# A change to a kernel

A Trainium2 kernel in Tile for eight cores. Each change is traced through the code before it is run; then its result is given, and at the end why.

## The inputs

From the reference program:

~~~python
kernel_name = 'mk_adaln_d1_jaxref_r8_25ebad'
~~~

The reference program's inputs, by name, type and shape, before any split over the cores:

~~~text
L0_attn_hidden_states: bfloat16 [8, 256, 256]
L0_attn_Wq: bfloat16 [256, 256]
L0_attn_Wk: bfloat16 [64, 256]
L0_attn_Wv: bfloat16 [64, 256]
L0_attn_Wo: bfloat16 [256, 256]
L0_ffn_gate_w: bfloat16 [16, 256]
L0_ffn_expert_bias: bfloat16 [16]
L0_ffn_w1: bfloat16 [16, 256, 176]
L0_ffn_w2: bfloat16 [16, 176, 256]
L0_ffn_w3: bfloat16 [16, 256, 176]
L0_ffn_sw1: bfloat16 [256, 352]
L0_ffn_sw2: bfloat16 [352, 256]
L0_ffn_sw3: bfloat16 [256, 352]
L0_c: bfloat16 [8, 256]
L0_wmod: bfloat16 [256, 1536]
~~~

## The kernel

This version passes the check below.

~~~python
import numpy as np
import ml_dtypes
import concourse.bass as bass
from concourse import mybir
from concourse.libnrt import PhysicalAddress, get_dma_mask_from_physical, logical_to_physical_core_id
BF = mybir.dt.bfloat16
F32 = mybir.dt.float32
AF = mybir.ActivationFunctionType
OP = mybir.AluOpType
AX = mybir.AxisListType
EIGHT = ("core_a", "core_b", "hbm")
def input_shard_spec():
    return {
        "L0_attn_hidden_states": (EIGHT, None, None),
        "L0_c": (EIGHT, None),
    }
def _rope_tables():
    inv = (1.0 / np.float32(1000000.0) ** (np.arange(0, 32, 2, dtype=np.float32) / np.float32(32))).astype(np.float32)
    fr = np.arange(256, dtype=np.float32)[:, None] * inv[None, :]
    cos = np.concatenate([np.cos(fr), np.cos(fr)], 1)
    sin = np.concatenate([-np.sin(fr), np.sin(fr)], 1)
    t = np.stack([cos, sin], 1).astype(np.float32)
    return np.ascontiguousarray(t.reshape(2, 128, 2, 32).transpose(1, 0, 2, 3).reshape(128, 128)).astype(ml_dtypes.bfloat16)
NEG = -30000.0
C_ID, C_MA, C_MB, C_B20, C_B21, C_L, C_F = range(7)
def _consts():
    c = np.zeros((128, 7, 128), np.float32)
    c[:, C_ID] = np.eye(128)
    r = np.arange(128) % 64
    w = np.arange(128)
    c[:, C_MA] = np.where(w[None] <= r[:, None], 0.0, NEG)
    c[:, C_MB] = np.where((w[None] >= r[:, None] + 1) & (w[None] <= r[:, None] + 64), 0.0, NEG)
    t = np.arange(128)
    b20 = np.zeros((128, 128))
    b20[t[64:], t[64:] - 64] = 1
    b20[:64, 0] = 1
    b21 = np.zeros((128, 128))
    b21[t[:64], t[:64] + 64] = 1
    b21[64:, 0] = 1
    c[:, C_B20] = b20
    c[:, C_B21] = b21
    c[:, C_L, 127] = 1
    c[:, C_F, 0] = 1
    return c.reshape(128, 7 * 128).astype(ml_dtypes.bfloat16)
def kernel(tc, ins, outs):
    nc = tc.nc
    out = outs[0]
    x_d = ins["L0_attn_hidden_states"]
    c_d = ins["L0_c"]
    V, S, G, T, SP = nc.vector, nc.scalar, nc.gpsimd, nc.tensor, nc.sync
    const_d = nc.inline_tensor(_consts(), name="k_consts")
    rope_d = nc.inline_tensor(_rope_tables(), name="k_rope")
    with tc.sbuf_pool(name="sb", bufs=1) as sb, tc.psum_pool(name="ps", bufs=1) as pp:
        def bank(n, shape, dt=F32, name="bank"):
            return pp.tile(shape, dt, tag=f"b{n}", name=name)
        def t(shape, dt, name):
            return sb.tile(shape, dt, name=name, tag=name)
        with tc.manual_schedule(engines={ET.PE, ET.Activation, ET.DVE, ET.Pool, ET.SP}):
            _body(tc, nc, ins, out, t, bank, sb, const_d, rope_d)
ET = mybir.EngineType
def _body(tc, nc, ins, out, t, bank, sb, const_d, rope_d):
    x_d = ins["L0_attn_hidden_states"]
    c_d = ins["L0_c"]
    V, S, G, T, SP = nc.vector, nc.scalar, nc.gpsimd, nc.tensor, nc.sync
    S.preload_act_table_set("exp_and_others")
    cT = t([128, 2], BF, "cT")
    G.dma_start(out=cT[:], in_=c_d[0].rearrange("(p j) -> p j", p=128))
    wz = t([128, 512], BF, "wz")
    V.memset(wz[:], 0.0)
    x = t([128, 2, 256], BF, "x")
    SP.dma_start(out=x[:], in_=x_d[0].rearrange("(t p) f -> p t f", p=128))
    wq = t([128, 2, 256], BF, "wq")
    S.dma_start(out=wq[:], in_=ins["L0_attn_Wq"][:, :].rearrange("(t p) f -> p t f", p=128))
    wmod = t([128, 2, 1536], BF, "wmod")
    wmod_v = ins["L0_wmod"][:, :].rearrange("(p j) f -> p j f", p=128)
    SP.dma_start(out=wmod[:, :, 0:512], in_=wmod_v[:, :, 0:512])
    wkv = t([128, 256], BF, "wkv")
    S.dma_start(out=wkv[0:64, :], in_=ins["L0_attn_Wk"][:, :])
    SP.dma_start(out=wkv[64:128, :], in_=ins["L0_attn_Wv"][:, :])
    rope = t([128, 2, 2, 32], BF, "rope")
    SP.dma_start(out=rope[:], in_=rope_d[:, :].rearrange("p (a b c) -> p a b c", a=2, b=2))
    idt = t([128, 128], BF, "idt")
    idn = idt[:]
    G.memset(idn, 0.0)
    G.affine_select(out=idn, in_=idn, compare_op=OP.not_equal, fill=1.0, base=0, pattern=[[-1, 128]], channel_multiplier=1)
    cen = t([128, 128], BF, "cen")
    G.tensor_copy(cen[:], idn)
    for p0 in (64, 96):
        G.tensor_scalar(cen[p0:p0 + 32, p0:p0 + 32], idt[p0:p0 + 32, p0:p0 + 32], -1.0 / 32, None, OP.add)
    con = t([128, 7, 128], BF, "con")
    SP.dma_start(out=con[:], in_=const_d[:, :].rearrange("p (a b) -> p a b", a=7))
    SP.dma_start(out=wmod[:, :, 512:1536], in_=wmod_v[:, :, 512:1536])
    wo = t([128, 2, 256], BF, "wo")
    SP.dma_start(out=wo[:], in_=ins["L0_attn_Wo"][:, :].rearrange("(t p) f -> p t f", p=128))
    gw = t([16, 256], BF, "gw")
    SP.dma_start(out=gw[:], in_=ins["L0_ffn_gate_w"][:, :])
    eb = t([128, 16], BF, "eb")
    SP.dma_start(out=eb[:], in_=ins["L0_ffn_expert_bias"][:].unsqueeze(0).to_broadcast([128, 16]))
    sw13 = t([128, 2, 2, 384], BF, "sw13")
    G.memset(sw13[:, :, :, 352:384], 0.0)
    SP.dma_start(out=sw13[:, 0, :, 0:352], in_=ins["L0_ffn_sw1"][:, :].rearrange("(j p) f -> p j f", p=128))
    SP.dma_start(out=sw13[:, 1, :, 0:352], in_=ins["L0_ffn_sw3"][:, :].rearrange("(j p) f -> p j f", p=128))
    w13 = t([128, 2, 2, 16, 176], BF, "w13")
    for m, nm_ in ((0, "L0_ffn_w1"), (1, "L0_ffn_w3")):
        v = ins[nm_][:, :, :].rearrange("e (j p) i -> j p e i", p=128)
        for j in range(2):
            SP.dma_start(out=w13[:, m, j], in_=v[j])
    sw2 = t([128, 3, 256], BF, "sw2")
    SP.dma_start(out=sw2[:, 0:2], in_=ins["L0_ffn_sw2"][0:256, :].rearrange("(t p) d -> p t d", p=128))
    SP.dma_start(out=sw2[0:96, 2], in_=ins["L0_ffn_sw2"][256:352, :])
    w2 = t([128, 22, 256], BF, "w2")
    w2v = ins["L0_ffn_w2"][:, :, :].rearrange("e i d -> (e i) d").rearrange("(p t) d -> p t d", p=128)
    SP.dma_start(out=w2[:], in_=w2v)
    vn = t([128, 2, 2, 33], BF, "vn")
    g3 = t([128, 25, 256], BF, "g3")
    cmp = t([128, 2, 4, 4], F32, "cmp")
    mhalf = t([128, 1], F32, "mhalf")
    G.memset(mhalf[:], -0.5)
    st = t([128, 2, 6], F32, "st")
    mv = t([128, 2, 2], F32, "mv")
    ve = t([128, 2], F32, "ve")
    rs = t([128, 2], F32, "rs")
    std = t([128, 2], BF, "std")
    xc = t([128, 2, 256], BF, "xc")
    th = t([128, 2], F32, "th")
    S.activation(th[:], cT[:], AF.Tanh, scale=0.5)
    ch = t([128, 2], F32, "ch")
    scf = t([128, 2], F32, "scf")
    sc = t([128, 3, 2], BF, "sc")
    res = t([128, 2, 2], F32, "res")
    for tt in range(2):
        V.bn_stats(st[:, tt], x[:, tt])
    V.tensor_scalar(ch[:], cT[:], 0.5, None, OP.mult)
    V.scalar_tensor_tensor(scf[:], th[:], 1.0, ch[:], OP.add, OP.mult)
    for tt in range(2):
        V.bn_aggr(mv[:, tt], st[:, tt])
    V.tensor_copy(sc[:, 0], scf[:])
    for tt in range(2):
        V.tensor_scalar(xc[:, tt], x[:, tt], mv[:, tt, 0:1], None, OP.subtract)
    G.tensor_scalar(ve[:], mv[:, :, 1], 1e-5, None, OP.add)
    G.tensor_tensor(rs[:], ve[:], mhalf[:, 0:1].to_broadcast([128, 2]), OP.pow)
    G.tensor_tensor(std[:], ve[:], rs[:], OP.mult)
    G.tensor_tensor(res[:, 0], scf[:], sc[:, 0], OP.subtract)
    G.tensor_copy(sc[:, 1], res[:, 0])
    G.tensor_tensor(res[:, 1], res[:, 0], sc[:, 1], OP.subtract)
    G.tensor_copy(sc[:, 2], res[:, 1])
    rsq = t([128, 2], F32, "rsq")
    G.tensor_tensor(rsq[:], rs[:], rs[:], OP.mult)
    G.memset(vn[:, :, :, 32:33], 1.0)
    ind = t([128, 4], BF, "ind")
    G.memset(ind[:], 0.0)
    for h in range(4):
        G.memset(ind[32 * h:32 * h + 32, h:h + 1], 1.0)
    wqkvT = t([128, 2, 384], BF, "wqkvT")
    warm_ps = bank(3, [128, 512], name="warm_ps")
    def warm0(n):
        for _ in range(n):
            T.matmul(warm_ps[:], wz[:, 0:128], wz[:], start=True, stop=True)
    warm0(5)
    wps = bank(1, [128, 2, 256], BF, name="wT_ps")
    wps2 = bank(6, [128, 2, 128], name="wT2_ps")
    for j in range(2):
        for ot in range(2):
            T.transpose(wps[:, j, ot * 128:(ot + 1) * 128], wq[:, ot, j * 128:(j + 1) * 128], idn)
    S.copy(wqkvT[:, :, 0:256], wps[:])
    S.preload_act_table_set("sqrt_and_others")
    warm0(1)
    hps = []
    def xtrans(tt):
        ps = [bank(n, [128, 128], BF, name="hT_ps") for n in ((2, 7), (3, 5))[tt]]
        hps.append(ps)
        for j in range(2):
            T.transpose(ps[j][:], xc[:, tt, j * 128:(j + 1) * 128], idn)
    mps = bank(0, [128, 512], name="mod_ps")
    for n in (2, 3, 0, 1):
        for k in range(2):
            T.matmul(mps[:, n:n + 1], wmod[:, k, n * 128:(n + 1) * 128], sc[:, 0, k:k + 1], start=(k == 0), stop=(k == 1))
    xtrans(0)
    for j in range(2):
        T.matmul(wps2[:, j], wkv[:, j * 128:(j + 1) * 128], cen[:], start=True, stop=True)
    xtrans(1)
    sab = t([128, 2], BF, "sab")
    ca1 = t([128, 2], F32, "ca1")
    V.tensor_scalar(ca1[:], mps[:, 2:4], 1.0, None, OP.add)
    V.tensor_copy(sab[:], mps[:, 0:2])
    hT = t([128, 2, 256], BF, "hT")
    for tt in range(2):
        for j in range(2):
            V.tensor_scalar(hT[:, j, tt * 128:(tt + 1) * 128], hps[tt][j][:], ca1[:, j:j + 1], None, OP.mult)
        if tt == 0:
            V.tensor_copy(wqkvT[:, :, 256:384], wps2[:])
    for z in range(2):
        T.matmul(mps[0:1, 128 + z * 128: 256 + z * 128], std[:, z:z + 1], idn, start=True, stop=True, skip_group_check=True)
    stdr = t([1, 256], BF, "stdr")
    S.copy(stdr[:], mps[0:1, 128:384])
    bps = [bank(1, [1, 256], name="bias_ps"), bank(6, [1, 128], name="bias2_ps")]
    biasr = t([1, 384], BF, "biasr")
    for z, (lo, hi) in enumerate(((0, 256), (256, 384))):
        for j in range(2):
            T.matmul(bps[z][:], sab[:, j:j + 1], wqkvT[:, j, lo:hi], start=(j == 0), stop=(j == 1))
    V.tensor_copy(biasr[:, 0:256], bps[0][:])
    S.copy(biasr[:, 256:384], bps[1][:])
    qps = []
    for tt in range(2):
        qps.append(bank(4 + tt, [128, 384], name="qkv_ps"))
    def qkv(tt, j):
        T.matmul(qps[tt][:], hT[:, j, tt * 128:(tt + 1) * 128], wqkvT[:, j], start=(j == 0), stop=False)
    def shift(tt):
        T.matmul(qps[tt][:], stdr[:, tt * 128:(tt + 1) * 128], biasr[:], start=False, stop=True)
    qkv(0, 0)
    qkv(0, 1)
    qkv(1, 0)
    shift(0)
    qkv(1, 1)
    shift(1)
    qcp = []
    def qkvc(tt, gs=(0, 1, 2)):
        if 0 in gs:
            qcp.append(bank(2 + tt, [128, 3, 128], name="qkvc_ps"))
        ps = qcp[tt]
        for g in gs:
            for j in range(2):
                T.matmul(ps[:, g], wqkvT[:, j, g * 128:(g + 1) * 128], hT[:, j, tt * 128:(tt + 1) * 128], start=(j == 0), stop=False)
            T.matmul(ps[:, g], biasr[:, g * 128:(g + 1) * 128], stdr[:, tt * 128:(tt + 1) * 128], start=False, stop=True)
    sqT = t([128, 2, 3, 128], BF, "sqT")
    s2p = [bank((7, 1)[tt], [128, 12], name="s2_ps") for tt in range(2)]
    def square(tt):
        S.activation(sqT[:, tt], qcp[tt][:], AF.Square)
    def s2mm(tt):
        for g in range(3):
            T.matmul(s2p[tt][:, 4 * g:4 * g + 4], sqT[:, tt, g], ind[:], start=True, stop=True)
    qf = t([128, 2, 12, 32], BF, "qf")
    for tt in range(2):
        S.activation(qf[:, tt].rearrange("p h d -> p (h d)"), qps[tt][:], AF.Identity, scale=rs[:, tt:tt + 1])
    qkvc(0)
    square(0)
    qkvc(1, (0, 1))
    s2mm(0)
    qkvc(1, (2,))
    m23 = bank(6, [128, 16], name="mod2_ps")
    m2 = m23[:, 0:12].rearrange("p (j n) -> p j n", j=4)
    m3 = m23[:, 12:16]
    for j in range(4):
        for k in range(2):
            base = (512, 640, 1280, 1408)[j]
            T.matmul(m2[:, j], wmod[:, k, base: base + 128], sc[:, :, k], start=(k == 0), stop=(k == 1))
    for n in range(4):
        for k in range(2):
            base = 768 + n * 128
            T.matmul(m3[:, n:n + 1], wmod[:, k, base: base + 128], sc[:, 0, k:k + 1], start=(k == 0), stop=(k == 1))
    gas = t([128, 4], F32, "gas")
    gaf = t([128, 6], F32, "gaf")
    gb = t([128, 2, 256], F32, "gb")
    def floor_mag(eng, dst, g, shape, name):
        ab = t(shape, F32, name + "_ab")
        sn = t(shape, F32, name + "_sn")
        eng.tensor_scalar(ab[:], g[:], 0.25, -0.25, OP.max, OP.add)
        eng.tensor_scalar(sn[:], g[:], -0.25, None, OP.min)
        eng.tensor_tensor(ab[:], ab[:], sn[:], OP.add)
        eng.tensor_scalar(sn[:], g[:], 0.0, 0.5, OP.is_ge, OP.mult)
        eng.tensor_tensor(dst, ab[:], sn[:], OP.add)
    sps = [None] * 4
    def masks(i):
        sp = sps[i] = bank(i, [128, 4, 128], name="s_ps")
        T.matmul(sp[:, 1:4], idn, con[:, C_MB].unsqueeze(1).to_broadcast([128, 3, 128]), start=True, stop=False, skip_group_check=True)
        T.matmul(sp[:, 0], idn, con[:, C_MA], start=False, stop=False, skip_group_check=True)
    masks(0)
    masks(2)
    ra = t([128, 2, 10, 32], BF, "ra")
    rb = t([128, 2, 10, 32], BF, "rb")
    rr = t([128, 2, 10, 32], BF, "rr")
    s1 = t([128, 2, 10], F32, "s1")
    mq = t([128, 2, 12], F32, "mq")
    G.memset(mq[:], 0.0)
    eps6 = t([128, 1], F32, "eps6")
    G.memset(eps6[:], 1e-6)
    sdq = t([128, 2, 12], F32, "sdq")
    var = t([128, 2, 12], F32, "var")
    rq = t([128, 2, 12], F32, "rq")
    nb = t([128, 2, 2], F32, "nb")
    qs = t([128, 2, 4, 128], BF, "qs")
    qkT = t([128, 4, 256], BF, "qkT")
    dga = t([128, 6, 128], BF, "dga")
    ones = t([128, 128], BF, "ones")
    G.memset(ones[:], 1.0)
    def rope_mul(eng, tt, a, e):
        n = e - a
        eng.tensor_tensor(ra[:, tt, a:e], qf[:, tt, a:e], rope[:, tt, 0].unsqueeze(1).to_broadcast([128, n, 32]), OP.mult)
        for z in range(2):
            eng.tensor_tensor(rb[:, tt, a:e, z * 16:(z + 1) * 16], qf[:, tt, a:e, (1 - z) * 16:(2 - z) * 16],
                              rope[:, tt, 1, z * 16:(z + 1) * 16].unsqueeze(1).to_broadcast([128, n, 16]), OP.mult)
    def rope_add(eng, tt, a, e):
        eng.tensor_tensor(rr[:, tt, a:e], ra[:, tt, a:e], rb[:, tt, a:e], OP.add)
    def stats(tt):
        V.tensor_reduce(s1[:, tt], rr[:, tt], AX.X, OP.add)
    def stats2(tt):
        V.scalar_tensor_tensor(mq[:, tt, 0:10], s1[:, tt], 1.0 / 32, s1[:, tt], OP.mult, OP.mult)
    def stats3(tt):
        V.scalar_tensor_tensor(var[:, tt], s2p[tt][:], rsq[:, tt:tt + 1], mq[:, tt], OP.mult, OP.subtract)
        S.activation(sdq[:, tt], var[:, tt], AF.Sqrt, bias=eps6[:], scale=1.0 / 32)
    def stats4(tt):
        V.reciprocal(rq[:, tt], sdq[:, tt])
    def qnorm(tt):
        V.tensor_tensor(qs[:, tt, 0:2].rearrange("p a (h d) -> p (a h) d", d=32), rr[:, tt, 0:8],
                        rq[:, tt, 0:8].unsqueeze(2).to_broadcast([128, 8, 32]), OP.mult)
    def knorm(tt, heads=(0, 1)):
        for a in heads:
            V.tensor_scalar(qs[:, tt, 2 + a].rearrange("p (r d) -> p r d", d=32), rr[:, tt, 8 + a].unsqueeze(1).to_broadcast([128, 4, 32]),
                            rq[:, tt, 8 + a:9 + a], nb[:, tt, a:a + 1], OP.mult, OP.add)
    qTp = {}
    def qktrans(tt):
        qTp[tt] = [bank(4 + tt, [128, 2, 128], BF, name="qkT_ps"), bank((7, 6)[tt], [128, 2, 128], BF, name="kT_ps")]
        for a in (0, 1, 3, 2):
            T.transpose(qTp[tt][a // 2][:, a % 2], qs[:, tt, a], idn)
    def qkcopy(tt):
        for lo, hi in ((0, 2), (2, 4)):
            (V.tensor_copy, S.copy)[tt](qkT[:, lo:hi, tt * 128:(tt + 1) * 128], qTp[tt][lo // 2][:])
    woT = [t([128, 256], BF, f"woT{j}") for j in range(2)]
    vw_ps = bank(7, [128, 4, 66], name="vw_ps")
    B = {(0, 0): C_ID, (0, 1): C_L, (1, 0): C_ID, (1, 1): C_F, (2, 0): C_B20, (2, 1): C_B21, (3, 0): C_F, (3, 1): C_ID}
    vw = t([128, 4, 66], BF, "vw")
    def emit_vw():
        for b in range(4):
            for tt in range(2):
                T.matmul(vw_ps[:, b], con[:, B[b, tt]], vn[:, tt].rearrange("p h d -> p (h d)"), start=(tt == 0), stop=(tt == 1))
        S.copy(vw[:], vw_ps[:])
    scl = 256.0 / (np.sqrt(32.0) * 30.0)
    x2 = t([128, 2, 256], F32, "x2")
    st2 = t([128, 2, 6], F32, "st2")
    mv2 = t([128, 2, 2], F32, "mv2")
    rs2 = t([128, 2], F32, "rs2")
    sd2 = t([128, 2], F32, "sd2")
    eps5 = t([128, 1], F32, "eps5")
    xh2 = t([128, 2, 2, 128], BF, "xh2")
    h2T = t([128, 2, 256], BF, "h2T")
    attT = t([128, 2, 256], BF, "attT")
    on = t([128, 4, 4, 32], BF, "on")
    ths, mxs, tms, prs, pTps, pTs, ops = ({} for _ in range(7))
    def scores(u):
        hf, i = divmod(u, 4)
        for b in (2 * hf, 2 * hf + 1):
            k0 = (0, 0, 64, 128)[b]
            for hh in range(2):
                T.matmul(sps[i][hh * 64:(hh + 1) * 64, b], qkT[32 * i:32 * i + 32, hh, 64 * b:64 * b + 64],
                         qkT[32 * i:32 * i + 32, 2 + hh, k0:k0 + 128], start=False, stop=True, skip_group_check=True,
                         tile_position=(32 * i, 64 * hh))
    def tanh(u):
        hf, i = divmod(u, 4)
        ths[u] = t([128, 2, 128], F32, f"th{u}")
        S.activation(ths[u][:], sps[i][:, 2 * hf:2 * hf + 2], AF.Tanh, scale=float(scl))
    def vmax(u):
        mxs[u] = t([128, 2], F32, f"mx{u}")
        V.tensor_reduce(mxs[u][:], ths[u][:], AX.X, OP.max)
    def vsub(u, eng=V):
        tms[u] = t([128, 2, 128], F32, f"tm{u}")
        eng.tensor_tensor(tms[u][:], ths[u][:], mxs[u][:].unsqueeze(2).to_broadcast([128, 2, 128]), OP.subtract)
    def exp(u):
        prs[u] = t([128, 2, 128], BF, f"pr{u}")
        S.activation(prs[u][:], tms[u][:], AF.Exp, scale=30.0)
    def ptrans(u):
        pTps[u] = bank(4 + u % 2, [128, 2, 128], BF, name="pT_ps")
        for b in range(2):
            T.transpose(pTps[u][:, b], prs[u][:, b], idn)
    def pcopy(u):
        pTs[u] = t([128, 2, 128], BF, f"pT{u}")
        if u in (3,):
            S.copy(pTs[u][:], pTps[u][:])
        else:
            V.tensor_copy(pTs[u][:], pTps[u][:])
    def pv(u):
        hf, i = divmod(u, 4)
        if u % 2 == 0:
            opp[u // 2] = bank(6 + u // 2 % 2, [128, 2, 2, 33], name="o_ps")
        ops[u] = opp[u // 2][:, u % 2]
        for b in range(2):
            for hh in range(2):
                T.matmul(ops[u][hh * 64:(hh + 1) * 64, b], pTs[u][:, b, hh * 64:(hh + 1) * 64], vw[:, 2 * hf + b, 33 * hh:33 * hh + 33],
                         start=True, stop=True, tile_position=(0, 64 * hh))
    rcs, opp = {}, {}
    def orecip(v):
        rcs[v] = t([128, 2, 2], F32, f"rc{v}")
        V.reciprocal(rcs[v][:], opp[v][:, :, :, 32])
    def omul(v):
        hf, i = divmod(2 * v, 4)
        V.tensor_tensor(on[:, 2 * hf:2 * hf + 2, i:i + 2].rearrange("p b i d -> p i b d"), opp[v][:, :, :, 0:32],
                        rcs[v][:].unsqueeze(3).to_broadcast([128, 2, 2, 32]), OP.mult)
    def post1a(tt):
        otp = bank((3, 1)[tt], [128, 2, 128], BF, name="oT_ps")
        for b in range(2):
            T.transpose(otp[:, b], on[:, 2 * tt + b].rearrange("p i d -> p (i d)"), idn)
        return otp
    def post1b(tt, otp):
        V.tensor_copy(attT[:, :, tt * 128:(tt + 1) * 128].rearrange("p h (b r) -> p b h r", b=2), otp[:].rearrange("p b (h r) -> p b h r", h=2))
    xps = []
    for tt in range(2):
        xps.append(None)
    def post2a(tt):
        xps[tt] = bank(2 + tt, [128, 256], name="wo_ps")
        T.matmul(xps[tt][:], idn, x[:, tt], start=True, stop=False)
    def post2(tt):
        for j in range(2):
            T.matmul(xps[tt][:], attT[:, j, tt * 128:(tt + 1) * 128], woT[j][:], start=False, stop=(j == 1))
    def bn2(tt):
        V.bn_stats(st2[:, tt], xps[tt][:])
        V.bn_aggr(mv2[:, tt], st2[:, tt])
    def warm(n, w=512, b=4):
        ps = bank(b, [128, 512], name="warm_ps")
        for w in (n if isinstance(n, tuple) else (w,) * n):
            T.matmul(ps[:, 0:w], wz[:, 0:128], wz[:, 0:w], start=True, stop=True)
    def rb_half(tt, z):
        V.tensor_tensor(rb[:, tt, 0:8, z * 16:(z + 1) * 16], qf[:, tt, 0:8, (1 - z) * 16:(2 - z) * 16],
                        rope[:, tt, 1, z * 16:(z + 1) * 16].unsqueeze(1).to_broadcast([128, 8, 16]), OP.mult)
    sb_ = t([128, 2], F32, "sb_")
    cb1 = t([128, 2], F32, "cb1")
    rope_mul(V, 0, 0, 8)
    rope_mul(G, 0, 8, 10)
    rope_add(V, 0, 0, 8)
    rope_add(G, 0, 8, 10)
    V.tensor_tensor(ra[:, 1, 0:8], qf[:, 1, 0:8], rope[:, 1, 0].unsqueeze(1).to_broadcast([128, 8, 32]), OP.mult)
    rope_mul(G, 1, 8, 10)
    rope_add(G, 1, 8, 10)
    rb_half(1, 0)
    rb_half(1, 1)
    stats(0)
    rope_add(V, 1, 0, 8)
    stats2(0)
    stats3(0)
    square(1)
    s2mm(1)
    masks(3)
    masks(1)
    stats(1)
    V.tensor_reduce(gas[:], m2, AX.X, OP.add)
    stats4(0)
    stats2(1)
    V.scalar_tensor_tensor(nb[:, 0], s1[:, 0, 8:10], -1.0 / 32, rq[:, 0, 8:10], OP.mult, OP.mult)
    S.activation(qs[:, 0, 3].rearrange("p (r d) -> p r d", d=32), rr[:, 0, 9].unsqueeze(1).to_broadcast([128, 4, 32]), AF.Identity,
                 bias=nb[:, 0, 1:2], scale=rq[:, 0, 9:10])
    stats3(1)
    S.preload_act_table_set("exp_and_others")
    qnorm(0)
    knorm(0, (0,))
    qktrans(0)
    stats4(1)
    V.scalar_tensor_tensor(nb[:, 1], s1[:, 1, 8:10], -1.0 / 32, rq[:, 1, 8:10], OP.mult, OP.mult)
    floor_mag(G, gaf[:, 0:4], gas, [128, 4], "ga")
    for tt in range(2):
        G.tensor_tensor(vn[:, tt, :, 0:32], qf[:, tt, 10:12], rq[:, tt, 10:12].unsqueeze(2).to_broadcast([128, 2, 32]), OP.mult)
        G.tensor_scalar(dga[:, tt], idn, gaf[:, tt:tt + 1], None, OP.mult)
    qkcopy(0)
    V.tensor_copy(sb_[:], m3[:, 0:2])
    V.tensor_scalar(cb1[:], m3[:, 2:4], 1.0, None, OP.add)
    gbb = t([128, 2], BF, "gbb")
    G.tensor_copy(gbb[:], gaf[:, 2:4])
    def dgates(lo, hi):
        for hb in range(lo, hi):
            G.tensor_scalar(dga[:, hb], idn, gaf[:, hb:hb + 1], None, OP.mult)
    for u in range(4):
        scores(u)
    qnorm(1)
    knorm(1)
    qktrans(1)
    tanh(0)
    tanh(1)
    vmax(0)
    qkcopy(1)
    emit_vw()
    vmax(1)
    vsub(0)
    vsub(1, G)
    wops = []
    def wo_trans(j):
        wops.append(bank(j, [128, 256], name="woT_ps"))
        for hb in range(2):
            T.matmul(wops[j][:, hb * 128:(hb + 1) * 128], wo[:, hb, j * 128:(j + 1) * 128], dga[:, hb], start=True, stop=True)
    def ln2(tt):
        S.activation(sd2[:, tt:tt + 1], mv2[:, tt, 1:2], AF.Sqrt, bias=eps5[:])
    hps2 = {}
    def h2trans(tt, js=(0, 1)):
        for j in (js if isinstance(js, tuple) else (js,)):
            hps2[tt, j] = bank(((0, 6), (6, 7))[tt][j], [128, 128], name="h2T_ps")
            T.matmul(hps2[tt, j][:], xh2[:, tt, j], dgr[:, tt], start=True, stop=True)
    def h2mod(tt):
        for j in range(2):
            o = h2T[:, j, tt * 128:(tt + 1) * 128]
            if j == tt:
                S.activation(o, hps2[tt, j][:], AF.Identity, bias=sb_[:, j:j + 1], scale=cb1[:, j:j + 1])
            else:
                V.tensor_scalar(o, hps2[tt, j][:], cb1[:, j:j + 1], sb_[:, j:j + 1], OP.mult, OP.add)
    for k in range(2, 7):
        tanh(k)
        exp(k - 2)
        ptrans(k - 2)
        if k in (4, 5):
            wo_trans(k - 4)
        if k == 2:
            scores(4)
            scores(5)
        if k in (3, 4):
            scores(k + 3)
        vmax(k)
        if k == 5:
            orecip(0)
        if 0 <= k - 3:
            pcopy(k - 3)
        if k == 5:
            omul(0)
        if 0 <= k - 3:
            pv(k - 3)
        vsub(k, G)
        if k == 4:
            V.reciprocal(gaf[:, 4:6], gbb[:])
    dgates(2, 6)
    G.memset(eps5[:], 1e-5)
    G.memset(cmp[:], 0.0)
    tanh(7)
    exp(5)
    ptrans(5)
    post2a(0)
    S.copy(woT[0][:], wops[0][:])
    vmax(7)
    orecip(1)
    pcopy(4)
    omul(1)
    pv(4)
    otp0 = post1a(0)
    vsub(7)
    exp(6)
    ptrans(6)
    S.copy(woT[1][:], wops[1][:])
    exp(7)
    S.preload_act_table_set("sqrt_and_others")
    pcopy(5)
    pv(5)
    post1b(0, otp0)
    ptrans(7)
    orecip(2)
    pcopy(6)
    omul(2)
    post2(0)
    pv(6)
    pcopy(7)
    pv(7)
    V.bn_stats(st2[:, 0], xps[0][:])
    orecip(3)
    V.bn_aggr(mv2[:, 0], st2[:, 0])
    omul(3)
    ln2(0)
    nb2 = t([128, 1], F32, "nb2")
    V.tensor_scalar(nb2[:], mv2[:, 0, 0:1], -1.0, None, OP.mult)
    gbp = bank(4, [128, 2, 256], name="gb_ps")
    for j in range(4):
        T.matmul(gbp[:, j // 2, (j % 2) * 128:(j % 2 + 1) * 128], ones[:], dga[:, 2 + j], start=True, stop=True)
    post2a(1)
    gps = bank(5, [128, 2, 16], BF, name="gT_ps")
    for j in range(2):
        T.transpose(gps[:, j], gw[:, j * 128:(j + 1) * 128], idn[0:16, 0:16])
    gT = t([128, 2, 16], BF, "gT")
    dgr = t([128, 2, 128], BF, "dgr")
    def rdiag(tt):
        if tt == 0:
            V.reciprocal(rs2[:, tt:tt + 1], sd2[:, tt:tt + 1])
        V.tensor_scalar(dgr[:, tt], idn, rs2[:, tt:tt + 1], None, OP.mult)
    S.activation(xh2[:, 0].rearrange("p j q -> p (j q)"), xps[0][:], AF.Identity, bias=nb2[:])
    rdiag(0)
    otp1 = post1a(1)
    h2trans(0)
    post1b(1, otp1)
    post2(1)
    S.copy(gT[:], gps[:])
    S.copy(gb[:], gbp[:])
    h2mod(0)
    bn2(1)
    S.preload_act_table_set("silu_and_others")
    ve2 = t([128, 1], F32, "ve2")
    G.tensor_scalar(ve2[:], mv2[:, 1, 1:2], 1e-5, None, OP.add)
    G.tensor_tensor(rs2[:, 1:2], ve2[:], mhalf[:], OP.pow)
    S.copy(x2[:, 0], xps[0][:])
    V.tensor_scalar(xh2[:, 1].rearrange("p j q -> p (j q)"), xps[1][:], mv2[:, 1, 0:1], None, OP.subtract)
    rdiag(1)
    V.tensor_copy(x2[:, 1], xps[1][:])
    order = [22, 23, 24] + list(range(22))
    pairs = [order[i:i + 2] for i in range(0, 25, 2)]
    NP = len(pairs)
    def lhs(m, j, ft):
        if ft < 22:
            return w13[:, m, j].rearrange("p e (q t) -> p (e q) t", t=22)[:, :, ft]
        lo = (ft - 22) * 128
        return sw13[:, m, j, lo:lo + 128]
    cwB = t([128, 256], BF, "cwB")
    ph = {}
    def gemm1a(p, m, q, j, lo, hi):
        if (p, m) not in ph:
            ph[p, m] = bank((4, 0, 2)[p % 3] + m, [128, 2, 256], name=("h1_ps", "h3_ps")[m])
        ft = pairs[p][q]
        T.matmul(ph[p, m][:, q, lo:hi], lhs(m, j, ft), h2T[:, j, lo:hi], start=(j == 0), stop=(j == 1), skip_group_check=True)
    def gemm1(p, ms=(0, 1), lo=0, hi=256, qs=(0, 1)):
        for m in ms:
            for q in qs:
                if q < len(pairs[p]):
                    for j in range(2):
                        gemm1a(p, m, q, j, lo, hi)
    sls, h3s = {}, {}
    def act1(p, lo=0, hi=256):
        n = len(pairs[p])
        if p not in sls:
            sls[p] = sb.tile([128, 2, 256], BF, name="sl", tag="sl", bufs=6)
            h3s[p] = sb.tile([128, 2, 256], BF, name="h3s", tag="h3s", bufs=6)
        S.activation(sls[p][:, 0:n, lo:hi], ph[p, 0][:, 0:n, lo:hi], AF.Silu)
        S.copy(h3s[p][:, 0:n, lo:hi], ph[p, 1][:, 0:n, lo:hi])
    def prod(p, eng=V):
        if 24 in pairs[p]:
            segs = [(ft, q, q + 1) for q, ft in enumerate(pairs[p])]
        else:
            segs = [(pairs[p][0], 0, len(pairs[p]))]
        for f0, q0, q1 in segs:
            eng.tensor_tensor(g3[:, f0:f0 + q1 - q0], sls[p][:, q0:q1], h3s[p][:, q0:q1], OP.mult)
    def cwmul(p):
        for q, ft in enumerate(pairs[p]):
            if ft < 22:
                (G if q == 0 and p in (3, 5, 7, 9) else V).tensor_tensor(g3[:, ft], g3[:, ft], cwB[:], OP.mult)
    pieces = [(0, 0, 256), (1, 0, 128), (1, 128, 256)]
    yps = [None] * 3
    cnt = [0] * 3
    def gemm2(p, z):
        tt, lo, hi = pieces[z]
        if yps[z] is None:
            yps[z] = bank((6, 7, 0)[z], [128, hi - lo], name="y_ps")
        for ft in pairs[p]:
            M = 96 if ft == 24 else 128
            rhs = w2[:, ft, lo:hi] if ft < 22 else sw2[0:M, ft - 22, lo:hi]
            T.matmul(yps[z][:], g3[0:M, ft, tt * 128:(tt + 1) * 128], rhs, start=(cnt[z] == 0), stop=(cnt[z] == 24))
            cnt[z] += 1
            if cnt[z] == 20 and tt == 1:
                T.matmul(yps[z][:], idn, x2g[:, tt, lo:hi], start=False, stop=False)
    every = [[t([128, 3 + g, 256], BF, f"every{tt}{g}") for g in range(2)] for tt in range(2)]
    for j in range(2):
        for m in range(2):
            gemm1a(0, m, 0, j, 0, 128)
    gemm1(0, hi=128, qs=(1,))
    gemm1(1, hi=128)
    h2trans(1)
    act1(0, hi=128)
    h2mod(1)
    act1(1, hi=128)
    gemm1(2, hi=128)
    x2g = t([128, 2, 256], BF, "x2g")
    G.tensor_tensor(x2g[:, 1], x2[:, 1], gb[:, 1], OP.mult)
    for j in range(2):
        for m in range(2):
            gemm1a(0, m, 0, j, 128, 256)
    lg = bank(6, [128, 2, 16], name="lg_ps")
    for tt in range(2):
        for j in range(2):
            T.matmul(lg[:, tt], h2T[:, j, tt * 128:(tt + 1) * 128], gT[:, j], start=(j == 0), stop=(j == 1))
    tg = t([128, 2, 16], F32, "tg")
    S.activation(tg[:], lg[:], AF.Tanh, scale=0.5)
    gemm1(0, lo=128, qs=(1,))
    act1(0, lo=128)
    gemm1(1, lo=128)
    act1(1, lo=128)
    gemm1(2, lo=128)
    act1(2)
    gemm1(3)
    act1(3)
    sg = t([128, 2, 16], F32, "sg")
    V.tensor_scalar(sg[:], tg[:], 0.5, 0.5, OP.mult, OP.add)
    sbi = t([128, 2, 16], F32, "sbi")
    V.tensor_tensor(sbi[:], sg[:], eb[:].unsqueeze(1).to_broadcast([128, 2, 16]), OP.add)
    gs = t([128, 2, 4], F32, "gs")
    V.tensor_reduce(gs[:], sbi[:].rearrange("p t (g e) -> p t g e", g=4), AX.X, OP.max)
    for g in range(4):
        if g > 0:
            V.tensor_tensor(cmp[:, :, g, 0:g], gs[:, :, 0:g], gs[:, :, g:g + 1].to_broadcast([128, 2, g]), OP.is_ge)
        if g < 3:
            V.tensor_tensor(cmp[:, :, g, g + 1:4], gs[:, :, g + 1:4], gs[:, :, g:g + 1].to_broadcast([128, 2, 3 - g]), OP.is_gt)
    rk = t([128, 2, 4], F32, "rk")
    V.tensor_reduce(rk[:], cmp[:], AX.X, OP.add)
    ng = t([128, 2, 4], F32, "ng")
    V.tensor_scalar(ng[:], rk[:], 1.5, -1e30, OP.is_ge, OP.mult)
    ms = t([128, 2, 16], F32, "ms")
    V.tensor_tensor(ms[:].rearrange("p t (g e) -> p t g e", g=4), sbi[:].rearrange("p t (g e) -> p t g e", g=4),
                    ng[:].unsqueeze(3).to_broadcast([128, 2, 4, 4]), OP.add)
    m8 = t([128, 2, 8], F32, "m8")
    sel = t([128, 2, 16], F32, "sel")
    for tt in range(2):
        V.max(m8[:, tt], ms[:, tt])
        V.tensor_scalar(sel[:, tt], ms[:, tt], m8[:, tt, 3:4], None, OP.is_ge)
    wu = t([128, 2, 16], F32, "wu")
    V.tensor_tensor(wu[:], sel[:], sg[:], OP.mult)
    ws = t([128, 2], F32, "ws")
    V.tensor_reduce(ws[:], wu[:], AX.X, OP.add)
    wr = t([128, 2], F32, "wr")
    V.reciprocal(wr[:], ws[:])
    cwx = t([128, 2, 16, 8], BF, "cwx")
    for tt in range(2):
        V.tensor_scalar(cwx[:, tt], wu[:, tt].unsqueeze(2).to_broadcast([128, 16, 8]), wr[:, tt:tt + 1], None, OP.mult)
    cw_ps = bank(7, [128, 256], name="cw_ps")
    prod(0, G)
    prod(1, G)
    for pair in every:
        for e in pair:
            G.memset(e[:], 0.0)
    for p in range(4, NP):
        gemm1(p)
        act1(p)
        if p >= 5:
            gemm2(p - 5, 0)
        if p == 5:
            for tt in range(2):
                T.matmul(cw_ps[:, tt * 128:(tt + 1) * 128], cwx[:, tt].rearrange("p e r -> p (e r)"), idn, start=True, stop=True)
            prod(2)
            V.tensor_copy(cwB[:], cw_ps[:])
            cwmul(1)
            cwmul(2)
            prod(3)
            cwmul(3)
        if p >= 6:
            prod(p - 2)
            cwmul(p - 2)
    for p in range(NP - 2, NP):
        prod(p)
        cwmul(p)
    for p in range(NP - 5, NP - 2):
        gemm2(p, 0)
    gemm2(0, 1)
    gemm2(1, 1)
    gemm2(NP - 2, 0)
    gemm2(2, 1)
    gemm2(3, 1)
    gemm2(NP - 1, 0)
    with tc.collective(replica_groups=[list(range(8))], shared_outs=[e[:] for pair in every for e in pair], sems=4) as cc:
        for z in range(2):
            mine = t([128, 256], BF, f"mine{z}")
            if z == 0:
                y0 = t([128, 256], F32, "y0")
                V.tensor_tensor(y0[:], yps[0][:], gb[:, 0], OP.mult)
                V.tensor_tensor(mine[:], y0[:], x2[:, 0], OP.add)
            else:
                for p in range(4, NP):
                    gemm2(p, 1)
                V.tensor_tensor(mine[:, 0:128], yps[1][:], gb[:, 0, 0:128], OP.mult)
                for p in range(NP):
                    gemm2(p, 2)
                V.tensor_tensor(mine[:, 128:256], yps[2][:], gb[:, 0, 128:256], OP.mult)
            rows = out[:, z * 128:(z + 1) * 128, :].rearrange("r p f -> p r f")
            SP.dma_start(out=rows[:, 0], in_=mine[:])
            for arm in tc.SwitchCoreId([ET.Pool]):
                rank = arm.logical % 8
                base = arm.logical - rank
                phys = [logical_to_physical_core_id(base + r, arm.node_id_4) for r in range(8)]
                masks = [get_dma_mask_from_physical(p, phys[0]) for p in phys]
                to = PhysicalAddress.from_phys(phys[0])
                if rank:
                    g, slot = (0, rank - 1) if rank < 4 else (1, rank - 4)
                    cc.remote_dma(every[z][g][:, slot], mine[:], remote_sem=cc.sems[2 * z + g], pid=to.pnc, routing_id=to.rid,
                                  dma_engine_mask=masks[rank])
                else:
                    if z == 0:
                        cc.wait_entry_barrier(synchronizes=[])
                    for g, (lo, hi) in enumerate(((1, 4), (4, 8))):
                        cc.wait_inc(cc.sems[2 * z + g], sum(bin(m).count("1") for m in masks[lo:hi]), acquire=[every[z][g][:]])
            for g, (lo, hi) in enumerate(((1, 4), (4, 8))):
                SP.dma_start(out=rows[:, lo:hi], in_=every[z][g][:])
~~~

## The check

Each version is built for the chip and then run in the instruction-level simulator with its race detector on. The run must end, and the outputs must be finite and agree with the reference within bounds. A version can fail by a data race, a semaphore race, a deadlock, NaN or inf, wrong values, a read of memory that it has not written, or a refusal by the build. The simulator fills memory that was never written with NaN and refuses most reads of bytes that still belong to an earlier tile. Tile gives a tile its slot at its first write; tiles of one tag take their slots in the order in which the code first writes them, while other ready work may be reordered; a deadlock over slots is found when the kernel is built.

## Change 1, to the kernel above

~~~diff
--- before.py
+++ after.py
@@ -465,6 +465,7 @@
     vmax(0)
     qkcopy(1)
     emit_vw()
+    warm((512, 512, 256))
     vmax(1)
     vsub(0)
     vsub(1, G)
@@ -508,6 +509,8 @@
         if 0 <= k - 3:
             pv(k - 3)
         vsub(k, G)
+        if k < 5:
+            warm((384,), b=7)
         if k == 4:
             V.reciprocal(gaf[:, 4:6], gbb[:])
     dgates(2, 6)
~~~

### Trace

1. Hunk by hunk.
- Hunk 1 adds `warm((512, 512, 256))` after `emit_vw()`. It uses the default `b=4`, so one new fp32 `[128, 512]` tile of tag `b4` takes three matmuls from `wz`.
- Hunk 2 adds `if k < 5: warm((384,), b=7)` at the end of loop trips k = 2, 3, 4. That is three tiles of tag `b7`, one matmul of 384 columns each.

2. Is the call legal Python and a legal matmul? `def warm(n, w=512, b=4)` stands before the rope code, ahead of both call sites. A tuple `n` is iterated directly: `for w in (n if isinstance(n, tuple) else (w,) * n)`. Widths are 512, 512, 256 and 384. The output is at most 512 fp32 = 2048 bytes, exactly one bank. The operands are `wz[:, 0:128]` and `wz[:, 0:w]`, bf16 in SBUF and 512 columns wide, and all of `wz` is written by `V.memset(wz[:], 0.0)`. `warm0` issues the same kind of instruction. No new SBUF tile appears.

3. Tag `b4` in code order: `qkv_ps` of tt=0, then `qkT_ps` from `qktrans(0)` (`bank(4 + tt, ...)`), then the new tile, then `pT_ps` for u = 0, 2, 4, 6, then `gb_ps`. Does any access to `qkT_ps` come after the new first write? Its readers are the two `V.tensor_copy` of `qkcopy(0)`, of which only the first half reads bank 4. `qkcopy(0)` stands before `scores(0)`, well above the new line. `qktrans(1)` uses banks 5 and 6. The old tile is therefore finished in program order, and the new write depends on Vector's copy.

4. Can that dependency close a cycle? PE's new call depends on Vector's `qkcopy(0)`. That copy needs `qktrans(0)`, already ahead on PE. The Vector instructions before it need `stats4(1)`, which rests on `s2mm(1)` and `S.activation(sdq...)`, all issued earlier. Nothing ahead of it on Vector waits on a PE instruction after the warm call, so no cycle forms.

5. Next owner of bank 4: `ptrans(0)` at trip k=2. The warm tile has no reader; only PE writes it, and PE then writes the transpose. The Trainium skill's PSUM page says matmuls start and complete in program order, so writes land in issue order. It warns about different row tiles in one bank: the warm matmul and the transpose both use K = 128, with no tile position, so that case is absent. The transposes overwrite 2 × 128 columns, and `pcopy(0)` reads just those.

6. Tag `b7` in order: `hT_ps`, `s2_ps` of tt=0, `kT_ps` of tt=0, `vw_ps`, new tiles at k = 2, 3, 4, then `o_ps`. Is `vw_ps` still live at k=2? Its only reader is `S.copy(vw[:], vw_ps[:])` inside `emit_vw`, before the loop. Later `pv` reads SBUF `vw`. On ScalarE that copy follows `tanh(0)`, `tanh(1)` and `qkcopy(1)`; these need scores 0 and 1 and `qktrans(1)`, all earlier on PE. The wait can be met.

7. Does a `b=7` warm fall between the writes and reads of an `o_ps` tile? `pv(u)` takes `bank(6 + u // 2 % 2)`.
- k=2: no `pv`; warm in 7.
- k=3: `pv(0)` opens bank 6; warm in 7.
- k=4: `pv(1)` writes bank 6; warm in 7.
- k=5: `k < 5` is false; `pv(2)` opens bank 7 after the last warm.
- k=6: `pv(3)` in bank 7, no warm.

One trip further would have put a warm inside `opp[1]`; the guard stops exactly before it.

8. Do the `start=True` clears harm an open accumulation? The long-open groups are the mask-plus-score sums in banks 0 to 3. The clear covers only the bank written, 4 or 7, and no group is open there at those points: the `vw_ps` pairs have stopped and been copied, and the `pv` matmuls are single. `pv` column tiles write bank 7 later with `start=True`.

9. At k=2 the PE order is `ptrans(0)`, `scores(4)`, `scores(5)`, warm; at k=4 it is `ptrans(2)`, `wo_trans(0)`, `scores(7)`, `pv(1)`, warm. Row-tiled scores target banks 0 to 3, so neighbouring warms never share their bank. The warms at k=3 and k=4 follow PE-only tiles and need no cross-engine wait.

10. Weighing: no value is altered, every new bank tenancy falls between finished and unopened tiles, and no cycle appears. The riskiest access is the `b=7` warm at k=4, closed by `if k < 5:` against `pv(2)` first opening bank 7 at k=5. The forecast is a pass.

Verdict before the run: it passes the check (chance of passing: 96 in 100).

### Result

The version passed the check.

## Why change 1 passed

A near version deadlocked:

~~~text
concourse.bass_interp.DeadlockException: Deadlock detected!
Tile warm_ps_561 (needed by I-562, InstMatmult from kernel.py::409) is waiting for a slot of tag 'b7' of pool 'ps' (bufs=1); all of that tag's slots are held by o_ps_554.
If the tiles on a line above must be live at the same time, raise bufs= for their tag or give some of them another tag.
Core 0, ins I-568, InstMatmult from kernel.py::363 deadlocked waiting for instruction I-562, InstMatmult from kernel.py::409 to start in instruction I-568
Core 0, ins I-569, InstMatmult from kernel.py::363 deadlocked waiting for instruction I-568, InstMatmult from kernel.py::363 to start in instruction I-569
[cut]
~~~

From that version to this one:

~~~diff
--- before.py
+++ after.py
@@ -510,6 +510,6 @@
             pv(k - 3)
         vsub(k, G)
-        if k < 6:
-            warm((256,), b=7)
+        if k < 5:
+            warm((384,), b=7)
         if k == 4:
             V.reciprocal(gaf[:, 4:6], gbb[:])
~~~

The version holds because every `warm((384,), b=7)` comes before bank 7 gets its first `o_ps` tile. The pool has one slot per tag. `pv` takes `bank(6 + u // 2 % 2, ...)`, so `pv(0)` and `pv(1)` share bank 6, and `pv(2)` at k = 5 opens `opp[1]` in bank 7. That tile stays live until `pv(3)` at k = 6 has filled its other half and `orecip(1)` and `omul(1)` have read it. The guard `if k < 5:` makes k = 4 the last warm trip.

The near version had `if k < 6:`, which adds a warm at k = 5, after `pv(2)`. Its message says `warm_ps_561`, needed by I-562, waits for the `b7` slot held by `o_ps_554`. The warm stands ahead of `pv(3)` on the tensor queue, and `o_ps_554` cannot be released before `pv(3)`. The instructions I-568 and I-569, shown stuck behind I-562, are `InstMatmult` too, so they stand on that queue. The width change from 256 to 384 columns plays no part, since both fit one bank.

The deciding rule is this: a tile is released only after its last accessor, and one slot cannot hold two tiles. At k = 2 the earlier `vw_ps` is already consumed by `S.copy(vw[:], vw_ps[:])`.

On a chip. No chip run of this version is shown, and a pass in the simulator leaves that open.

The trace in hindsight. Step 7 decided it: it ran k = 2 to 6, put `pv(2)` in bank 7 at k = 5, and said a further trip would place a warm inside `opp[1]`. The near version's message shows exactly that collision. Recounted: the warms fall at k = 2, 3 and 4; the tag order in step 6 is `hT_ps`, `s2_ps`, `kT_ps`, `vw_ps`, warms, `o_ps`; and the tensor orders in step 9 match the loop. The pass settles that the wait for `vw_ps` can be met. No step rested on left-out lines.

To carry over. When filler matmuls are added inside an unrolled loop on a tag with one slot, find the trip at which another tile of that tag opens and the last access that frees it, and check that no filler is issued between them on the engine that must still make an access.
